# Reordering of the attention phase's opening across ScalarE, VectorE and TensorE (first keys, values, query and scores)

A Trainium2 kernel in raw Bass, reviewed for correctness before it was run.

## The reference

~~~python
import numpy as np
import jax
import jax.numpy as jnp
def _softmax(x, axis=-1):
    return jax.nn.softmax(x, axis=axis)
def _gelu(x):
    return jax.nn.gelu(x, approximate=True)
def _silu(x):
    return jax.nn.silu(x)
def _sigmoid(x):
    return jax.nn.sigmoid(x)
def _layernorm(x, axis=-1, eps=1e-05):
    m = jnp.mean(x, axis=axis, keepdims=True)
    v = jnp.var(x, axis=axis, keepdims=True)
    return (x - m) / jnp.sqrt(v + eps)
def _scatter_add(tgt, idx, src, axis=0):
    return tgt.at[idx].add(src)
def _segment_sum(src, seg, n):
    return jax.ops.segment_sum(src, seg, n)
kernel_name = 'mk_hybrid_d1_jaxref_r8_a56867'
def setup_inputs(seed: int=0):
    np.random.seed(seed)
    _w = jnp.asarray
    def _L0_attn_a_setup():
        import jax, jax.numpy as jnp
        import numpy as np
        key = jax.random.key(seed)
        k1, k2, k3, k4 = jax.random.split(key, 4)
        batch, n_channels, t = (4, 256, 256)
        n_blocks, block_size, ks = (128, 64, 16)
        n_block_row = n_channels // block_size
        x = jax.random.normal(k1, (batch, n_channels, t), dtype=jnp.float32)
        block_values = jax.random.normal(k2, (n_blocks, block_size, block_size, ks), dtype=jnp.float32) * 0.05
        cols = jax.random.randint(k3, (n_blocks,), 0, n_block_row, dtype=jnp.int32)
        rows = jax.random.randint(k4, (n_blocks,), 0, n_block_row, dtype=jnp.int32)
        return {'x': x, 'block_values': block_values, 'cols': cols, 'rows': rows}
    _L0_attn_a_in = _L0_attn_a_setup()
    def _L0_attn_b_setup():
        import jax, jax.numpy as jnp
        import numpy as np
        B, T, D_MODEL = (2, 256, 256)
        N_HEADS, N_KV_HEADS, HEAD_DIM = (16, 4, 128)
        N_REP = N_HEADS // N_KV_HEADS
        EPS = 1e-06
        def _qknorm(t, scale):
            norm = jax.lax.rsqrt(jnp.mean(t * t, axis=-1, keepdims=True) + EPS)
            return t * norm * scale
        key = jax.random.key(seed)
        ks = jax.random.split(key, 5)
        return {'x': jax.random.normal(ks[0], (B, T, D_MODEL), dtype=jnp.float32), 'Wq': jax.random.normal(ks[1], (N_HEADS * HEAD_DIM, D_MODEL), dtype=jnp.float32) * 0.02, 'Wk': jax.random.normal(ks[2], (N_KV_HEADS * HEAD_DIM, D_MODEL), dtype=jnp.float32) * 0.02, 'Wv': jax.random.normal(ks[3], (N_KV_HEADS * HEAD_DIM, D_MODEL), dtype=jnp.float32) * 0.02, 'Wo': jax.random.normal(ks[4], (D_MODEL, N_HEADS * HEAD_DIM), dtype=jnp.float32) * 0.02, 'q_scale': jnp.ones((HEAD_DIM,), dtype=jnp.float32), 'k_scale': jnp.ones((HEAD_DIM,), dtype=jnp.float32)}
    _L0_attn_b_in = _L0_attn_b_setup()
    def _L0_ffn_setup():
        import jax, jax.numpy as jnp
        import numpy as np
        from jax import lax
        H = 256
        I = 176
        E = 16
        TOP_K = 6
        IS = 2 * I
        def _swiglu(x, w13_, w2_):
            gu = x @ w13_.T
            g, u = jnp.split(gu, 2, axis=-1)
            return jax.nn.silu(g) * u @ w2_.T
        key = jax.random.key(seed)
        ks = jax.random.split(key, 6)
        return {'hidden_states': jax.random.normal(ks[0], (1, 256, H), jnp.float32), 'gate_w': jax.random.normal(ks[1], (E, H), jnp.float32) * 0.02, 'w13': jax.random.normal(ks[2], (E, 2 * I, H), jnp.float32) * 0.02, 'w2': jax.random.normal(ks[3], (E, H, I), jnp.float32) * 0.02, 'sw13': jax.random.normal(ks[4], (2 * IS, H), jnp.float32) * 0.02, 'sw2': jax.random.normal(ks[5], (H, IS), jnp.float32) * 0.02}
    _L0_ffn_in = _L0_ffn_setup()
    _d = {'L0_attn_a_x': _L0_attn_a_in['x'], 'L0_attn_a_block_values': _L0_attn_a_in['block_values'], 'L0_attn_a_cols': _L0_attn_a_in['cols'], 'L0_attn_a_rows': _L0_attn_a_in['rows'], 'L0_attn_b_Wq': _L0_attn_b_in['Wq'], 'L0_attn_b_Wk': _L0_attn_b_in['Wk'], 'L0_attn_b_Wv': _L0_attn_b_in['Wv'], 'L0_attn_b_Wo': _L0_attn_b_in['Wo'], 'L0_attn_b_q_scale': _L0_attn_b_in['q_scale'], 'L0_attn_b_k_scale': _L0_attn_b_in['k_scale'], 'L0_ffn_gate_w': _L0_ffn_in['gate_w'], 'L0_ffn_w13': _L0_ffn_in['w13'], 'L0_ffn_w2': _L0_ffn_in['w2'], 'L0_ffn_sw13': _L0_ffn_in['sw13'], 'L0_ffn_sw2': _L0_ffn_in['sw2']}
    _x0 = _d['L0_attn_a_x']
    _d['L0_attn_a_x'] = jax.random.normal(jax.random.fold_in(jax.random.key(seed), 1), (2, 512, 256), dtype=_x0.dtype)
    del _x0
    return _d
def reference(L0_attn_a_x, L0_attn_a_block_values, L0_attn_a_cols, L0_attn_a_rows, L0_attn_b_Wq, L0_attn_b_Wk, L0_attn_b_Wv, L0_attn_b_Wo, L0_attn_b_q_scale, L0_attn_b_k_scale, L0_ffn_gate_w, L0_ffn_w13, L0_ffn_w2, L0_ffn_sw13, L0_ffn_sw2):
    def _L0_attn_a_ref(x, block_values, cols, rows):
        import jax, jax.numpy as jnp
        import numpy as np
        batch, n_channels, t = x.shape
        n_blocks, bs, _, ks = block_values.shape
        n_block_row = -(-n_channels // bs)
        pad = n_block_row * bs - n_channels
        if pad > 0:
            x = jnp.pad(x, ((0, 0), (0, pad), (0, 0)))
        xb = x.reshape(batch, n_block_row, bs, t)
        x_unfold = xb[:, cols].reshape(batch, n_blocks * bs, t)
        W = block_values.reshape(n_blocks * bs, bs, ks)
        o = jax.lax.conv_general_dilated(x_unfold, W, window_strides=(1,), padding=[(ks - 1, 0)], dimension_numbers=('NCH', 'OIH', 'NCH'), feature_group_count=n_blocks)
        o = o.reshape(batch, n_blocks, bs, t)
        y = jnp.zeros((batch, n_block_row, bs, t), o.dtype).at[:, rows].add(o)
        y = y.reshape(batch, n_block_row * bs, t)
        return y[:, :n_channels, :]
    def _L0_attn_b_ref(x, Wq, Wk, Wv, Wo, q_scale, k_scale):
        import jax, jax.numpy as jnp
        import numpy as np
        B, T, D_MODEL = (2, 256, 256)
        N_HEADS, N_KV_HEADS, HEAD_DIM = (16, 4, 128)
        N_REP = N_HEADS // N_KV_HEADS
        EPS = 1e-06
        def _qknorm(t, scale):
            norm = jax.lax.rsqrt(jnp.mean(t * t, axis=-1, keepdims=True) + EPS)
            return t * norm * scale
        b, t, _ = x.shape
        q = (x @ Wq.T).reshape(b, t, N_HEADS, HEAD_DIM).transpose(0, 2, 1, 3)
        k = (x @ Wk.T).reshape(b, t, N_KV_HEADS, HEAD_DIM).transpose(0, 2, 1, 3)
        v = (x @ Wv.T).reshape(b, t, N_KV_HEADS, HEAD_DIM).transpose(0, 2, 1, 3)
        q = _qknorm(q, q_scale)
        k = _qknorm(k, k_scale)
        k = jnp.repeat(k, N_REP, axis=1)
        v = jnp.repeat(v, N_REP, axis=1)
        scale = 1.0 / np.sqrt(HEAD_DIM).astype(np.float32)
        scores = jnp.einsum('bhtd,bhsd->bhts', q, k) * scale
        causal = jnp.tril(jnp.ones((t, t), dtype=bool))
        scores = jnp.where(causal, scores, jnp.finfo(scores.dtype).min)
        attn = jax.nn.softmax(scores, axis=-1)
        out = jnp.einsum('bhts,bhsd->bhtd', attn, v)
        out = out.transpose(0, 2, 1, 3).reshape(b, t, N_HEADS * HEAD_DIM)
        return out @ Wo.T
    def _L0_ffn_ref(hidden_states, gate_w, w13, w2, sw13, sw2):
        import jax, jax.numpy as jnp
        import numpy as np
        from jax import lax
        H = 256
        I = 176
        E = 16
        TOP_K = 6
        IS = 2 * I
        def _swiglu(x, w13_, w2_):
            gu = x @ w13_.T
            g, u = jnp.split(gu, 2, axis=-1)
            return jax.nn.silu(g) * u @ w2_.T
        B, S, Hd = hidden_states.shape
        x = hidden_states.reshape(-1, Hd)
        T = x.shape[0]
        scores = jax.nn.softmax(x @ gate_w.T, axis=-1)
        topk_w, topk_ids = lax.top_k(scores, TOP_K)
        topk_w = topk_w / (topk_w.sum(-1, keepdims=True) + 1e-20)
        combine = jnp.einsum('tk,tke->te', topk_w, jax.nn.one_hot(topk_ids, E, dtype=topk_w.dtype))
        def body(acc, ew):
            w13_e, w2_e, c_e = ew
            y = _swiglu(x, w13_e, w2_e)
            return (acc + c_e[:, None] * y, None)
        out, _ = lax.scan(body, jnp.zeros_like(x), (w13, w2, combine.T))
        out = out + _swiglu(x, sw13, sw2)
        return out.reshape(B, S, Hd)
    x = L0_attn_a_x
    x = x + _L0_attn_a_ref(_layernorm(x, axis=-1), L0_attn_a_block_values, L0_attn_a_cols, L0_attn_a_rows)
    x = x + _L0_ffn_ref(_layernorm(x, axis=-1), L0_ffn_gate_w, L0_ffn_w13, L0_ffn_w2, L0_ffn_sw13, L0_ffn_sw2)
    x = x + _L0_attn_b_ref(_layernorm(x, axis=-1), L0_attn_b_Wq, L0_attn_b_Wk, L0_attn_b_Wv, L0_attn_b_Wo, L0_attn_b_q_scale, L0_attn_b_k_scale)
    x = x + _L0_ffn_ref(_layernorm(x, axis=-1), L0_ffn_gate_w, L0_ffn_w13, L0_ffn_w2, L0_ffn_sw13, L0_ffn_sw2)
    return x
_drawn_inputs = setup_inputs
def setup_inputs(seed=0):
    import zlib
    import numpy as np
    out = dict(_drawn_inputs(seed))
    spreads = {'L0_attn_b_q_scale': (1.0, 0.6), 'L0_attn_b_k_scale': (1.0, 0.6)}
    factors = {'L0_attn_b_Wq': 8.0,
     'L0_attn_b_Wk': 8.0,
     'L0_attn_b_Wv': 6.618,
     'L0_attn_b_Wo': 6.627,
     'L0_ffn_gate_w': 8.0,
     'L0_ffn_w13': 8.0,
     'L0_ffn_w2': 8.0,
     'L0_ffn_sw13': 8.0,
     'L0_ffn_sw2': 8.0}
    for name, (base, spread) in spreads.items():
        noise = np.random.default_rng([zlib.crc32(name.encode()), seed]).standard_normal(out[name].shape)
        drawn = base * np.exp(spread * noise) if base else spread * noise
        out[name] = jnp.asarray(drawn.astype(out[name].dtype))
    for name, factor in factors.items():
        out[name] = (out[name] * factor).astype(out[name].dtype)
    return out
~~~

## The kernel before

This version passed the check below.

Parts that the change does not touch are left out, as marked.

~~~python
from contextlib import ExitStack
import concourse.bass as bass
from concourse import mybir
F32 = mybir.dt.float32
F32R = mybir.dt.float32r
BF16 = mybir.dt.bfloat16
I32 = mybir.dt.int32
ALU = mybir.AluOpType
ACT = mybir.ActivationFunctionType
AX_X = mybir.AxisListType.X
P = 128
B, C, D = 2, 512, 256
NT = B * C // P
GC = C // P
KH = D // P
NBLK, BS, KS = 128, 64, 16
NCB = C // BS
NST = KS // 2
XPITCH = 272
NPE, ND = 5, 3
OB, DB, RING = 8, 8, 6
NE, EI, TOPK = 16, 176, 6
NRT = NE * EI // P
SI = 2 * EI
SHARED = (SI - 2 * P, P, P)
NSH = len(SHARED)
NTILE = NSH + NRT
HALF = B * C // 2
HT = NT // 2
NH, NKV, HD = 16, 4, 128
REP = NH // NKV
NU = B * REP
NQ = C // P
POFF = [P * (j * (j + 1) // 2) for j in range(NQ + 1)]
TOFF = [P * sum(NQ - i for i in range(k)) for k in range(NQ + 1)]
FIRST_COLS = 2 * SHARED[0] + NE
FIRST_W2 = KH * FIRST_COLS
LN_EPS = 1e-5
QK_EPS = 1e-6
MASKED = -1e30
# ... lines 41 to 73 left out
def layernorm_engines(tag, factors, banks, fillers, added, ctx, nc, cm, pm, ps):
    sb = lambda n, s, d: ctx.enter_context(nc.sbuf_tensor(f"{tag}_{n}", s, d))
# ... lines 76 to 120 left out
def conv_phase(nc, cm, pm, ps, ins, following, prefetch, first_weights):
    with ExitStack() as ctx:
        sb = lambda n, s, d: ctx.enter_context(nc.sbuf_tensor(f"cv_{n}", s, d))
        NW = NCB * NCB
        CHUNK = OB * P
        DROW = ND * BS
        NDC = NBLK // DB
# ... lines 128 to 134 left out
        NLOW = NW // 4
# ... lines 136 to 166 left out
        X = pm["X"]
        EARLY, WARM = 11, 16
        BANKS = 4
        SB = BS // OB
        LAST_ORDER = (2, 3, 0, 1)
        ZEROED = 4
        LOW_PAIRS = [(c, r) for c in range(NCB // 2) for r in range(GC // 2)]
        FIRST_BLOCKS = 14
        BANK_BLOCKS = ((5,) * 8, (5,) * 8, (6, 6, 6, 6, 6, 4, 0, 0))
        PACE = (0, 0, 2, 2, 4, 4, 6, 8)
        LAST_PACE = (0, 0, 2, 2, 4, 4, 4, 8)
# ... lines 178 to 213 left out
        def scalar(a):
            def round_input(i):
# ... lines 216 to 219 left out
                a.activation(dst(xc_hi), src, ACT.Copy).then_inc(s["xc_hi_done"], 1)
            def round_banks(st, banks=range(SB)):
                slot = st % 2
                if 0 in banks:
# ... lines 224 to 297 left out
        def vector(v):
# ... lines 299 to 312 left out
            v.tensor_scalar(any_high[:], ps[0][0:1, 0:1], 0.5, None, ALU.is_ge).then_inc(s["flag_ready"], 1)
            def low_banks(st, banks=range(SB)):
                slot = st % 2
                for q in banks:
# ... lines 317 to 326 left out
            def load_pairs(d):
                return nc.values_load_multi_w_load_instructions(
                    line_pair[0:1, d * DB:(d + 1) * DB], engines=[mybir.EngineType.DVE], min_val=0, max_val=NW - 1,
                    skip_runtime_bounds_check_because="columns and rows are numbers of channel blocks, 0 to 7 each")[1]
            def add_block(i, pairs):
                d, n = divmod(i, DB)
                if n == 0:
# ... lines 334 to 421 left out
        def tensor(t):
            t.wait_ge(s["zeros_ready"], 1)
            def open_accumulators(steps):
                for n in steps:
                    t.matmul(ps[4 + n % GC][:], zeros[:, 0:P], zeros[:], start=n < GC, stop=False)
# ... lines 427 to 432 left out
            def sum_bank(st, q):
# ... lines 434 to 440 left out
                m.then_inc(s["summed"], 1)
            def products(st, c, r, half=None, last=False):
                w, tap = pair_index(c, 2 * r), st * 2
                batch = slice(0, B) if half is None else slice(half, half + 1)
# ... lines 445 to 550 left out
def ffn_phase(nc, cm, pm, ps, ins, tag, factors, turn_banks, unfinished, prefetched, following, qkv, first_weights, ended, closing, out):
    with ExitStack() as ctx:
        sb = lambda n, s, d: ctx.enter_context(nc.sbuf_tensor(f"{tag}_{n}", s, d))
        xt_hi, xt_lo, xt_hi_done, xt_done, ln = layernorm_engines(tag, factors, [ps[i] for i in turn_banks], 2, unfinished["added"],
                                                               ctx, nc, cm, pm, ps)
        WC = KH * 2 * P
# ... lines 557 to 571 left out
        NEP = NE + 2
# ... lines 573 to 583 left out
        LOGITS, TOKEN_WEIGHTS = 0, 1
        LOGITS_COPIED, EXPONENTS = 0, 3
        SHIFTED = 2
        w_in = [cm(f"{tag}_w_in{i}") for i in range(2)]
        X = pm["X"]
# ... lines 589 to 591 left out
        A, LAST = NTILE - 2, NTILE - 1
# ... lines 593 to 903 left out
        def tensor(t):
# ... lines 905 to 918 left out
            def gate_up(n, half, m, slot, rows, reuse):
# ... lines 920 to 936 left out
                for gu, q, out_rows, w, x in products:
# ... lines 938 to 941 left out
                    if new_half and gu == 0:
                        if q < 2 * KH and q % 2 == 0:
                            t.wait_ge(xt_hi_done, KH * n + q // 2 + 1)
                        elif q >= 2 * KH:
                            t.wait_ge(xt_done, KH * n + q - 2 * KH + 1)
                    mm = t.matmul((pg, pu)[gu][half][0:out_rows, :], w, x, start=q == 0, stop=q == 3 * KH - 1)
                mm.then_inc(s["gu_ready"], 1)
            def down(n, half, m, slot, hslot, rows, first):
                if half == 0:
                    t.wait_ge(s["w2_lo_done"], m + 1)
# ... lines 952 to 961 left out
            def gate_up_set(n, half, weights, st):
# ... lines 963 to 970 left out
                mm.then_inc(s["gu_ready"], 1)
            def down_set(hslot, weights, pairs, last):
                whi, wlo = (x[:, WC:WC + D] for x in weights)
                for p, q in pairs:
# ... lines 975 to 1028 left out
def attention_phase(nc, cm, pm, ps, ins, factors, unfinished, qkv, following, prefetch, first_weights, ended):
    with ExitStack() as ctx:
        sb = lambda n, s, d: ctx.enter_context(nc.sbuf_tensor(f"at_{n}", s, d))
        xt_hi, xt_lo, xt_hi_done, xt_done, ln = layernorm_engines("at", factors, [ps[i] for i in (4, 6, 5, 7)], 3, unfinished["added"], ctx, nc, cm, pm,
                                                               ps)
        GW = (REP + 2) * HD
        wraw = sb("wraw", [P, KH * GW], F32)
        wq_hi, wq_lo, wkv_hi, wkv_lo = qkv["parts"]
        oraw = sb("oraw", [P, REP * D], F32)
        wo_hi, wo_lo = sb("wo_hi", [P, REP, D], F32R), sb("wo_lo", [P, REP, D], F32R)
        scales, kq_scale = sb("scales", [P, 2], F32), sb("kq_scale", [P, 1], F32)
        ones = pm["ones"]
        ksum, ksum_eps, krs = sb("ksum", [P, NT], F32), sb("ksum_eps", [P, NT], F32), sb("krs", [P, NT], F32)
        ksq = sb("ksq", [P, NT, HD], F32)
        kn = sb("kn", [P, NT, HD], F32)
        kt_hi, kt_lo = sb("kt_hi", [P, B, C], F32R), sb("kt_lo", [P, B, C], F32R)
        v_hi, v_lo = sb("v_hi", [P, NT, HD], F32R), sb("v_lo", [P, NT, HD], F32R)
        qt_hi, qt_lo = sb("qt_hi", [P, 2, C], F32R), sb("qt_lo", [P, 2, C], F32R)
        qsq = sb("qsq", [P, 2, C], F32)
# ... lines 1048 to 1053 left out
        s = {n: cm(f"at_{n}") for n in (
            "scale_in", "scale_ready", "o_in", "acc_free", "wo_hi_done", "wo_lo_done", "kv_ready", "ksum_done", "ksum_eps_done", "krs_done", "kn_done", "kt_ready",
            "kt_hi_done", "kt_lo_done", "v_hi_done", "v_lo_done", "q_ready", "qsq_done", "qt_hi_done", "qt_lo_done",
            "qsum_ready", "qsum_done", "qrs_done", "s_ready", "max_done", "bias_done", "exp_done", "rec_done",
            "prob_done", "pt_ready", "pt_hi_done", "pt_lo_done", "o_ready", "ot_hi_done", "ot_lo_done", "y_ready")}
        s.update(qkv["s"])
        X = pm["X"]
        S_BANK = ((0, 0), (0, P), (1, 0), (2, 0))
        QSUM_COL = 3 * P
        Q_BANK, T_BANK, O_BANK = 3, 4, 7
        Y_BANKS = {False: (4, 5, 6, 7), True: (3, 0, 6, 7)}
        KV_BANK = (3, 0, 1, 2)
        FIRST_KV_BANK, FIRST_KT_BANK, FIRST_QSUM = (0, 1, 4, 5), (2, 7), ps[6][:, 0:NQ]
        T_CUTS = (0, TOFF[1], TOFF[2], TOFF[4])
        def opening(g):
            return isinstance(g, int) and g == 0
        def kv_bank(g, q):
            return ps[FIRST_KV_BANK[q] if opening(g) else KV_BANK[q]]
        def kt_bank(g, b):
            return ps[FIRST_KT_BANK[b] if opening(g) else b]
        def qsum_bank(g, u):
            return FIRST_QSUM if opening(g) and u == 0 else ps[1][:, QSUM_COL:QSUM_COL + NQ]
        def steps_of(k):
            return (k if k < NU else None, k - 1 if 1 <= k <= NU else None, k - 2 if 2 <= k <= NU else None,
# ... lines 1078 to 1089 left out
        def scalar(a):
            def round_kv_weights(g):
                a.wait_ge(s["w_in"], g * 16 + 16)
                qkv["round_kv"](a, wraw)
            def square_keys(g, banks):
                for q in banks:
                    a.wait_ge(s["kv_ready"], g * 4 + (q + 1))
                    kv = kv_bank(g, q)[:].rearrange("p (t f) -> p t f", t=2)
                    for j in range(2):
                        tt = 2 * q + j
                        a.activation(ksq[:, tt, :], kv[:, j, 0:HD], ACT.Square, accum_out=ksum[:, tt:tt + 1])\
                         .then_inc(s["ksum_done"], 1)
            def round_values(g, banks=range(4)):
                for q in banks:
                    kv = kv_bank(g, q)[:].rearrange("p (t f) -> p t f", t=2)
                    a.activation(v_hi[:, 2 * q:2 * q + 2, :], kv[:, :, HD:2 * HD], ACT.Copy).then_inc(s["v_hi_done"], 1)
            def query(g, u):
                a.wait_ge(s["q_ready"], g * NU + (u + 1))
# ... lines 1108 to 1119 left out
            def group_steps(g, ks, last):
                for k in ks:
                    score, turn, value, ahead = steps_of(k)
                    if score is not None:
                        sl = score % 2
                        for j in reversed(range(NQ)):
# ... lines 1126 to 1131 left out
                            a.activation(prob[:, sl, POFF[j]:POFF[j + 1]], ps[bank][:, col:col + n], ACT.Exp,
                                         bias=sbias[:, sl, j:j + 1], scale=qrs[:, sl, j:j + 1],
                                         accum_out=rsum[:, sl, j:j + 1]).then_inc(s["exp_done"], 1)
                    if opening(g) and k == 0:
                        round_keys(g, 1)
                    if ahead is not None and k > 1:
# ... lines 1138 to 1143 left out
                        for c in range(3):
                            a.wait_ge(s["pt_ready"], g * 3 * NU + (3 * turn + c + 1))
                            n = T_CUTS[c + 1] - T_CUTS[c]
                            a.activation(pt_hi[:, turn % 2, T_CUTS[c]:T_CUTS[c + 1]], ps[T_BANK + c][:, 0:n], ACT.Copy)\
                             .then_inc(s["pt_hi_done"], 1)
                    if k == 1:
                        a.wait_ge(s["o_in"], g * 16 + 16)
                        a.wait_ge(s["acc_free"], g * 4 + 4)
                        a.activation(wo_hi[:].rearrange("p h d -> p (h d)"), oraw[:], ACT.Copy)\
                         .then_inc(s["wo_hi_done"], 1)
                    if k == 2 and not last:
                        round_kv_weights(g + 1)
                    if k == NU - 1 and not last:
                        qkv["round_q"](a, wraw)
            def group(g, last):
                group_steps(g, range(1, NU + 1), last)
                if not last:
                    square_keys(g + 1, (2, 3))
                else:
                    first_weights["round"](a)
                output(g, NU - 1)
                if not last:
                    round_values(g + 1)
                    open_group(g + 1)
                    group_steps(g + 1, (0,), False)
            ln["scalar"](a, (0,))
            square_keys(0, (0, 1))
            ln["scalar"](a, (1,))
            round_values(0, (0, 1))
            query(0, 0)
            a.wait_ge(s["scale_ready"], 1)
            round_keys(0, 0)
            square_keys(0, (2, 3))
            round_values(0, (2, 3))
            group_steps(0, (0,), False)
            with a.Fori(0, NKV - 1) as g:
                group(g, False)
            group(NKV - 1, True)
            a.activation(pm["spare"][:], ones[:], ACT.Silu)
        def gpsimd(p):
            def key_factors(g, batches=range(B)):
                for b in batches:
                    part = slice(b * NQ, (b + 1) * NQ)
                    p.wait_ge(s["ksum_eps_done"], g * B + (b + 1))
                    p.tensor_tensor(krs[:, part], ksum_eps[:, part], pm["minus_half"][:, part], ALU.pow)\
                     .then_inc(s["krs_done"], 1)
            def query_factor(g, u):
                p.wait_ge(s["qsum_done"], g * NU + (u + 1))
                p.tensor_tensor(qrs[:, u % 2, :], qsum[:, u % 2, :], pm["minus_half"][:, 0:NQ], ALU.pow)\
                 .then_inc(s["qrs_done"], 1)
            def behind_probabilities(g, u):
                p.wait_ge(s["prob_done"], g * NU * NQ + NQ * (u + 1))
            def low_output_weights(g, part):
                p.wait_ge(s["wo_hi_done"], g + 1)
                heads = slice(part * REP // 2, (part + 1) * REP // 2)
                cols = slice(heads.start * D, heads.stop * D)
# ... lines 1200 to 1233 left out
        def vector(v):
            def key_sums(g, b):
                v.wait_ge(s["ksum_done"], g * NT + NQ * (b + 1))
                part = slice(b * NQ, (b + 1) * NQ)
                v.tensor_scalar(ksum_eps[:, part], ksum[:, part], 1.0 / HD, QK_EPS, ALU.mult, ALU.add)\
                 .then_inc(s["ksum_eps_done"], 1)
            def normal_keys(g, b):
                v.wait_ge(s["krs_done"], g * B + (b + 1))
                for tt in range(b * NQ, (b + 1) * NQ):
                    if tt % 2 == 0:
                        v.wait_ge(s["v_hi_done"], g * 4 + (tt // 2 + 1))
                    kv = kv_bank(g, tt // 2)[:].rearrange("p (t f) -> p t f", t=2)
                    v.tensor_scalar(kn[:, tt, :], kv[:, tt % 2, 0:HD], krs[:, tt:tt + 1], None, ALU.mult)\
                     .then_inc(s["kn_done"], 1)
            def values_low(g, b):
                for q in (2 * b, 2 * b + 1):
                    kv = kv_bank(g, q)[:].rearrange("p (t f) -> p t f", t=2)
                    v.tensor_tensor(v_lo[:, 2 * q:2 * q + 2, :], kv[:, :, HD:2 * HD],
                                    v_hi[:, 2 * q:2 * q + 2, :].bitcast(F32), ALU.subtract)\
                     .then_inc(s["v_lo_done"], 1)
            def keys_and_values(g):
                for b in range(B):
                    normal_keys(g, b)
                    values_low(g, b)
            def query_low(g, u):
                v.wait_ge(s["qt_hi_done"], g * NU + (u + 1))
                v.tensor_tensor(qt_lo[:, u % 2, :], ps[Q_BANK][:], qt_hi[:, u % 2, :].bitcast(F32), ALU.subtract)\
                 .then_inc(s["qt_lo_done"], 1)
            def query_sum(g, u):
                v.wait_ge(s["qsum_ready"], g * NU + (u + 1))
                v.tensor_scalar(qsum[:, u % 2, :], qsum_bank(g, u), HD * QK_EPS, None, ALU.add)\
                 .then_inc(s["qsum_done"], 1)
            def keys_low(g, b):
                v.wait_ge(s["kt_hi_done"], g * B + (b + 1))
                v.scalar_tensor_tensor(out=kt_lo[:, b, :], in0=kt_bank(g, b)[:], scalar=kq_scale[:, 0:1],
                                       in1=kt_hi[:, b, :].bitcast(F32), op0=ALU.mult, op1=ALU.subtract)\
                 .then_inc(s["kt_lo_done"], 1)
            def open_group(g):
                for b in range(B):
                    keys_low(g, b)
                query_low(g, 0)
            def output_low(g, u):
                v.wait_ge(s["ot_hi_done"], g * NU + (u + 1))
# ... lines 1277 to 1307 left out
            def group_steps(g, ks, pending):
                for k in ks:
                    score, turn, value, ahead = steps_of(k)
                    first = opening(g) and k == 0
                    second = opening(g) and k == 1
                    if value is not None:
                        transposed_low(g, value, (0,))
                    if score is not None:
                        maxima(g, score, (3, 2))
                    if first:
                        normal_keys(g, 1)
                    if k == 1:
                        probabilities(g, 0, (2, 3))
# ... lines 1321 to 1324 left out
                    if value is not None:
                        transposed_low(g, value, (2,))
                    if first:
                        values_low(g, 1)
                    if second:
                        keys_low(g, 1)
                    if pending and k == 1:
                        add_output(v, g - 1, 3)
                    if k <= 1:
                        query_low(g, ahead)
                    if k == 0:
                        query_sum(g, ahead)
                        probabilities(g, 0, (0, 1))
                    elif k == 1:
                        tiles_ahead = 0 if second else 2
                        probabilities(g, 1, range(tiles_ahead))
                        query_sum(g, ahead)
                        probabilities(g, 1, range(tiles_ahead, NQ))
                    elif score is not None:
                        probabilities(g, score)
                    if ahead is not None and k > 1:
                        query_low(g, ahead)
                    if value is not None:
                        output_low(g, value)
                    if ahead is not None and k > 1:
                        query_sum(g, ahead)
            def group(g, last):
                group_steps(g, range(2, NU + 1), False)
# ... lines 1353 to 1356 left out
                    key_sums(g + 1, 1)
                output_low(g, NU - 1)
                if not last:
                    keys_and_values(g + 1)
                for q in range(2):
                    add_output(v, g, q, last)
                if not last:
                    open_group(g + 1)
                if last:
                    v.wait_ge(s["acc_free"], g * 4 + 6)
                    following["statistics"](v, range(HT))
                    following["variances"](v, 0)
                add_output(v, g, 2, last)
                if not last:
                    query_sum(g + 1, 0)
                    group_steps(g + 1, (0, 1), True)
                else:
                    v.wait_ge(s["acc_free"], g * 4 + 7)
                    following["statistics"](v, range(HT, NT - 2))
                    following["variances"](v, 1)
                    following["normalize"](v, 0)
                    following["normalize"](v, 1)
            ln["first_half"](v, unfinished["finish"])
            v.wait_ge(s["scale_in"], 32)
            v.tensor_tensor(kq_scale[:], scales[:, 0:1], scales[:, 1:2], ALU.mult).then_inc(s["scale_ready"], 1)
            v.sem_inc(s["acc_free"], 4)
            key_sums(0, 0)
            ln["low_half"](v, 1)
            normal_keys(0, 0)
            values_low(0, 0)
            query_low(0, 0)
            keys_low(0, 0)
            query_sum(0, 0)
            key_sums(0, 1)
            group_steps(0, (0, 1), False)
            with v.Fori(0, NKV - 1) as g:
                v.wait_ge(s["acc_free"], g * 4 + 4)
                group(g, False)
            v.wait_ge(s["acc_free"], 4 * NKV)
            group(NKV - 1, True)
        def tensor(t):
            def triple(dst, lhs, rhs, start, stop, in_opened_bank=False):
                (lh, ll), (rh, rl) = lhs, rhs
                for q, (l, r) in enumerate(((lh, rh), (ll, rh), (lh, rl))):
                    m = t.matmul(dst, l, r, start=start and q == 0, stop=stop and q == 2,
                                 skip_group_check=in_opened_bank)
                return m
            def keys_and_values(g, banks):
                for q in banks:
                    for j in range(2):
                        tok = slice((2 * q + j) * P, (2 * q + j + 1) * P)
                        for k in range(KH):
                            m = triple(kv_bank(g, q)[:, j * 2 * HD:(j + 1) * 2 * HD],
                                       (xt_hi[:, k, tok], xt_lo[:, k, tok]),
                                       (wkv_hi[:, k, :], wkv_lo[:, k, :]), k == 0, k == KH - 1)
                    m.then_inc(s["kv_ready"], 1)
            def first_keys_and_values(banks, ready, between=None):
                def products(q, k, pairs, first, last):
                    steps = [(j, x, w) for j in range(2) for x, w in pairs]
                    for n, (j, x, w) in enumerate(steps):
                        tok = slice((2 * q + j) * P, (2 * q + j + 1) * P)
                        m = t.matmul(kv_bank(0, q)[:, j * 2 * HD:(j + 1) * 2 * HD], x[:, k, tok], w[:, k, :],
                                     start=first and n == 0, stop=last and n == len(steps) - 1,
                                     skip_group_check=True)
                    return m
                for k in range(KH):
                    t.wait_ge(xt_hi_done, ready + k + 1)
                    for q in banks:
                        products(q, k, ((xt_hi, wkv_hi), (xt_hi, wkv_lo)), k == 0, False)
                if between is not None:
                    between()
                for k in range(KH):
                    t.wait_ge(xt_done, ready + k + 1)
                    for q in banks:
                        m = products(q, k, ((xt_lo, wkv_hi),), False, k == KH - 1)
                        if k == KH - 1:
                            m.then_inc(s["kv_ready"], 1)
            def first_query(low):
                tok, col = slice(0, C), slice(0, HD)
                steps = [(k, wq_hi, xt_lo) for k in range(KH)] if low else \
                        [(k, w, xt_hi) for k in range(KH) for w in (wq_hi, wq_lo)]
                for n, (k, w, x) in enumerate(steps):
                    m = t.matmul(ps[Q_BANK][:], w[:, k, col], x[:, k, tok], start=not low and n == 0,
                                 stop=low and n == len(steps) - 1)
                if low:
                    m.then_inc(s["q_ready"], 1)
            def query(g, u):
                b, h = divmod(u, REP)
                if u >= 1:
                    t.wait_ge(s["qt_lo_done"], g * NU + u)
                tok = slice(b * C, (b + 1) * C)
                col = slice(h * HD, (h + 1) * HD)
                for k in range(KH):
                    m = triple(ps[Q_BANK][:], (wq_hi[:, k, col], wq_lo[:, k, col]),
                               (xt_hi[:, k, tok], xt_lo[:, k, tok]), k == 0, k == KH - 1)
                m.then_inc(s["q_ready"], 1)
            def query_sum(g, u):
                t.wait_ge(s["qsq_done"], g * NU + (u + 1))
                if u >= 1:
                    t.wait_ge(s["exp_done"], g * NU * NQ + (NQ * (u - 1) + 2))
                for j in range(NQ):
                    m = t.matmul(qsum_bank(g, u)[:, j:j + 1], qsq[:, u % 2, j * P:(j + 1) * P],
                                 ones[:, 0:1], start=True, stop=True)
                m.then_inc(s["qsum_ready"], 1)
            def turn_keys(g, b):
                if opening(g):
                    t.wait_ge(s["kn_done"], NQ * (b + 1))
                else:
                    t.wait_ge(s["v_lo_done"], g * 4 + (2 + b))
                for j in range(NQ):
                    m = t.transpose(kt_bank(g, b)[:, j * P:(j + 1) * P], kn[:, b * NQ + j, :], pm["ident"][:])
                m.then_inc(s["kt_ready"], 1)
            def open_group(g):
                for b in range(B):
                    turn_keys(g, b)
                t.wait_ge(s["wq_lo_done"], g + 1)
                query(g, 0)
            def group_steps(g, ks, last, pending=False):
                def scores(u):
                    b, sl = u // REP, u % 2
                    def open_bank(dst, mask):
                        t.matmul(dst, pm["ident_b"][:], mask, start=True, stop=False, skip_group_check=True)
                    def diagonal(j):
                        bank, col = S_BANK[j]
                        return ps[bank][:, col + j * P:col + (j + 1) * P]
                    if u >= 1:
                        t.wait_ge(s["exp_done"], g * NU * NQ + (NQ * (u - 1) + 1))
                    open_bank(diagonal(3), pm["causal"][:])
                    t.wait_ge(s["qt_lo_done"], g * NU + (u + 1))
                    for j in reversed(range(NQ)):
                        bank, col = S_BANK[j]
                        if j == 2:
                            t.wait_ge(s["qsum_done"], g * NU + (u + 1))
                            open_bank(diagonal(2), pm["causal"][:])
                            if u >= 1:
                                t.wait_ge(s["exp_done"], g * NU * NQ + NQ * u)
                            open_bank(ps[S_BANK[0][0]][:].rearrange("p (a c) -> p a c", a=2)[:, :, 0:P],
                                      pm["causal"][:].unsqueeze(1).to_broadcast([P, 2, P]))
                        q = slice(j * P, (j + 1) * P)
                        n = P * (j + 1)
                        triple(ps[bank][:, col:col + n], (qt_hi[:, sl, q], qt_lo[:, sl, q]),
                               (kt_hi[:, b, 0:n], kt_lo[:, b, 0:n]), False, True, True).then_inc(s["s_ready"], 1)
                def transposes(u):
                    sl = u % 2
                    t.wait_ge(s["prob_done"], g * NU * NQ + NQ * (u + 1))
                    for i in range(NQ):
                        bank = T_BANK + min(i, 2)
                        if u >= 1 and i < 3:
                            t.wait_ge(s["pt_lo_done"], g * 3 * NU + (3 * (u - 1) + i + 1))
                        base = TOFF[i] - T_CUTS[min(i, 2)]
                        for j in range(i, NQ):
                            c = base + (j - i) * P
                            p0 = POFF[j] + i * P
                            m = t.transpose(ps[bank][:, c:c + P], prob[:, sl, p0:p0 + P], pm["ident"][:])
                        if i != 2:
                            m.then_inc(s["pt_ready"], 1)
                def values(u):
                    b, sl = u // REP, u % 2
                    if u >= 1:
                        t.wait_ge(s["ot_lo_done"], g * NU + u)
                    for i in range(NQ):
# ... lines 1518 to 1523 left out
                for k in ks:
# ... lines 1525 to 1543 left out
                    if k == 1:
                        t.wait_ge(s["acc_free"], g * 4 + 3)
                        t.wait_ge(s["v_lo_done"], g * 4 + 4)
                    if k == 2:
                        t.wait_ge(s["acc_free"], g * 4 + 4)
# ... lines 1549 to 1556 left out
                    if ahead is not None:
                        query_sum(g, ahead)
                if NU in ks:
                    if not last:
# ... lines 1561 to 1567 left out
            def project(g, q, last=False, tiles=(0, 1)):
                b, j0 = divmod(2 * q, NQ)
                t.wait_ge(s["ot_lo_done"], g * NU + (REP * (b + 1)))
                for j in tiles:
                    tok = slice((j0 + j) * P, (j0 + j + 1) * P)
                    for h in range(REP):
                        m = triple(ps[Y_BANKS[last][q]][:, j * D:(j + 1) * D],
                                   (ot_hi[:, b * REP + h, tok], ot_lo[:, b * REP + h, tok]),
                                   (wo_hi[:, h, :], wo_lo[:, h, :]), h == 0, h == REP - 1)
                if 1 in tiles:
                    m.then_inc(s["y_ready"], 1)
            def group(g, last):
                group_steps(g, range(2, NU + 1), last)
                t.wait_ge(s["wo_lo_done"], g * 2 + 2)
                t.wait_ge(s["pt_lo_done"], g * 3 * NU + 3 * NU)
                if last:
                    project(g, 2, last)
                    project(g, 3, last)
                else:
                    project(g, 0)
                    project(g, 1)
                    open_group(g + 1)
                    project(g, 2)
                    t.wait_ge(s["kt_lo_done"], g * B + 2 * B)
                    query_sum(g + 1, 0)
                    group_steps(g + 1, (0, 1), False, pending=True)
            ln["tensor"](t, 0)
            t.wait_ge(s["wkv_lo_done"], 1)
            t.wait_ge(s["wq_lo_done"], 1)
            first_keys_and_values((0, 1), 0, lambda: first_query(False))
            ln["tensor"](t, 1)
            first_query(True)
            first_keys_and_values((2,), KH)
            turn_keys(0, 0)
            query_sum(0, 0)
            first_keys_and_values((3,), KH)
            t.wait_ge(s["v_lo_done"], 2)
            t.wait_ge(s["kt_lo_done"], 1)
            group_steps(0, (0, 1), False)
            with t.Fori(0, NKV - 1) as g:
                group(g, False)
            group(NKV - 1, True)
    def ended_attention(e):
        e.wait_ge(s["y_ready"], 4 * NKV)
    def added(t):
        t.wait_ge(s["acc_free"], 4 * NKV + 4)
    return dict(finish=last_output, added=added), ended_attention, (sync, scalar, gpsimd, vector, tensor)
def build(nc, ins, out):
    with ExitStack() as ctx:
        cm = lambda n: ctx.enter_context(nc.semaphore(n))
        sb = lambda n, s, d: ctx.enter_context(nc.sbuf_tensor(n, s, d))
        ps = [ctx.enter_context(nc.psum_tensor(f"bank{i}", [P, 512], F32)) for i in range(8)]
        pm = {
            "X": sb("X", [P, NT, D], F32),
            "xn": sb("xn", [P, NT, D], F32),
            "ident": sb("ident", [P, P], F32),
            "ident_b": sb("ident_b", [P, P], BF16),
            "causal": sb("causal", [P, P], BF16),
            "zeros": sb("zeros", [P, B * D], BF16),
            "ones": sb("ones", [P, 1], F32),
            "stats": sb("stats", [P, NT, 6], F32),
            "moments": sb("moments", [P, NT, 2], F32),
            "var_eps": sb("var_eps", [P, NT], F32),
            "rstd": sb("rstd", [P, NT], F32),
# ... lines 1632 to 1635 left out
            "minus_half": sb("minus_half", [P, B * NCB], F32),
            "held": sb("held", [P, 4 * KH * REP * HD], F32R),
        }
        qkv = attention_weights(cm, pm)
# ... lines 1640 to 1647 left out
        def first_ffn(sp):
            rows = SHARED[0]
            sp.dma_start(pm["first_w"][:, 0:FIRST_W2], ins["sw13_0"]).then_inc(first_in, 16)
            sp.dma_start(pm["first_w"][0:rows, FIRST_W2:FIRST_W2 + D], ins["sw2"][0:rows, :]).then_inc(first_in, 16)
        prefetch = [(first_ffn, lambda e: e.wait_ge(first_in, 32)),
                    (first_ffn, lambda e: e.wait_ge(first_in, 64))]
        first = [first_ffn_weights(tag, cm, pm, prefetch[i][1]) for i, tag in enumerate(("f1", "f2"))]
        rest, ended, conv = conv_phase(nc, cm, pm, ps, ins, factors[0], prefetch[0], first[0])
        rest, ended, ffn1 = ffn_phase(nc, cm, pm, ps, ins, "f1", factors[0], (6, 7, 4, 5), rest, prefetch[0],
                                      factors[1], qkv, first[0], ended, ((0, 2), (1, 3)), None)
        rest, ended, attention = attention_phase(nc, cm, pm, ps, ins, factors[1], rest, qkv, factors[2], prefetch[1],
                                                 first[1], ended)
        rest, ended, ffn2 = ffn_phase(nc, cm, pm, ps, ins, "f2", factors[2], (4, 5, 6, 7), rest, prefetch[1],
                                      None, None, first[1], ended, ((0, 1), (2, 3)), out)
        block = ctx.enter_context(nc.Block())
        @block.sync
# ... lines 1664 to 1692 left out
def kernel(**inputs):
# ... lines 1694 to 1699 left out
    layouts = {
# ... lines 1701 to 1712 left out
        "k_scale": a["attn_b_k_scale"],
        "wqkv": np.concatenate([a["attn_b_Wq"].reshape(NKV, REP * HD, KH, P), a["attn_b_Wk"].reshape(NKV, HD, KH, P),
                                a["attn_b_Wv"].reshape(NKV, HD, KH, P)], axis=1).transpose(0, 3, 2, 1)
                .reshape(NKV, P, KH * (REP + 2) * HD),
        "wo": a["attn_b_Wo"].reshape(D, NKV, REP, HD).transpose(1, 3, 2, 0).reshape(NKV, HD, REP * D),
    }
    r0 = 0
    for m, rows in enumerate(SHARED):
        parts = [shared13[0, r0:r0 + rows], shared13[1, r0:r0 + rows]]
        if m == 0:
# ... lines 1723 to 1727 left out
    for name, value in layouts.items():
        value = np.ascontiguousarray(value)
        arrays[f"in_{name}"] = value
        ins[name] = nc.dram_tensor(f"in_{name}", value.shape, mybir.dt.from_np(value.dtype), kind="ExternalInput").ap()
    out = nc.dram_tensor("out", (B, C, D), F32, kind="ExternalOutput").ap()
# ... lines 1733 to 1735 left out
~~~

## The change

The change shortens the opening of the attention phase. Batch 0's values are rounded and its keys normalised before the second layernorm half is finished, so TensorE can turn those keys earlier. The first key and value products are split into `first_high` and `first_low`, so the products that need only `xt_hi` for both remaining banks run while VectorE is still forming `xt_lo`. The wait on `v_lo_done` moves into `scores`, just before the first bank that needs it.

~~~diff
--- before.py
+++ after.py
@@ -1167,10 +1167,10 @@
                     open_group(g + 1)
                     group_steps(g + 1, (0,), False)
             ln["scalar"](a, (0,))
             square_keys(0, (0, 1))
+            round_values(0, (0, 1))
             ln["scalar"](a, (1,))
-            round_values(0, (0, 1))
             query(0, 0)
             a.wait_ge(s["scale_ready"], 1)
             round_keys(0, 0)
             square_keys(0, (2, 3))
@@ -1380,14 +1380,14 @@
             v.wait_ge(s["scale_in"], 32)
             v.tensor_tensor(kq_scale[:], scales[:, 0:1], scales[:, 1:2], ALU.mult).then_inc(s["scale_ready"], 1)
             v.sem_inc(s["acc_free"], 4)
             key_sums(0, 0)
+            normal_keys(0, 0)
             ln["low_half"](v, 1)
-            normal_keys(0, 0)
+            query_low(0, 0)
+            query_sum(0, 0)
+            keys_low(0, 0)
             values_low(0, 0)
-            query_low(0, 0)
-            keys_low(0, 0)
-            query_sum(0, 0)
             key_sums(0, 1)
             group_steps(0, (0, 1), False)
             with v.Fori(0, NKV - 1) as g:
                 v.wait_ge(s["acc_free"], g * 4 + 4)
@@ -1409,29 +1409,27 @@
                             m = triple(kv_bank(g, q)[:, j * 2 * HD:(j + 1) * 2 * HD],
                                        (xt_hi[:, k, tok], xt_lo[:, k, tok]),
                                        (wkv_hi[:, k, :], wkv_lo[:, k, :]), k == 0, k == KH - 1)
                     m.then_inc(s["kv_ready"], 1)
-            def first_keys_and_values(banks, ready, between=None):
-                def products(q, k, pairs, first, last):
-                    steps = [(j, x, w) for j in range(2) for x, w in pairs]
-                    for n, (j, x, w) in enumerate(steps):
-                        tok = slice((2 * q + j) * P, (2 * q + j + 1) * P)
-                        m = t.matmul(kv_bank(0, q)[:, j * 2 * HD:(j + 1) * 2 * HD], x[:, k, tok], w[:, k, :],
-                                     start=first and n == 0, stop=last and n == len(steps) - 1,
-                                     skip_group_check=True)
-                    return m
+            def first_products(q, k, pairs, first, last):
+                steps = [(j, x, w) for j in range(2) for x, w in pairs]
+                for n, (j, x, w) in enumerate(steps):
+                    tok = slice((2 * q + j) * P, (2 * q + j + 1) * P)
+                    m = t.matmul(kv_bank(0, q)[:, j * 2 * HD:(j + 1) * 2 * HD], x[:, k, tok], w[:, k, :],
+                                 start=first and n == 0, stop=last and n == len(steps) - 1,
+                                 skip_group_check=True)
+                return m
+            def first_high(banks, ready):
                 for k in range(KH):
                     t.wait_ge(xt_hi_done, ready + k + 1)
                     for q in banks:
-                        products(q, k, ((xt_hi, wkv_hi), (xt_hi, wkv_lo)), k == 0, False)
-                if between is not None:
-                    between()
-                for k in range(KH):
-                    t.wait_ge(xt_done, ready + k + 1)
-                    for q in banks:
-                        m = products(q, k, ((xt_lo, wkv_hi),), False, k == KH - 1)
-                        if k == KH - 1:
-                            m.then_inc(s["kv_ready"], 1)
+                        first_products(q, k, ((xt_hi, wkv_hi), (xt_hi, wkv_lo)), k == 0, False)
+            def first_low(banks, ready):
+                for q in banks:
+                    for k in range(KH):
+                        t.wait_ge(xt_done, ready + k + 1)
+                        m = first_products(q, k, ((xt_lo, wkv_hi),), False, k == KH - 1)
+                    m.then_inc(s["kv_ready"], 1)
             def first_query(low):
                 tok, col = slice(0, C), slice(0, HD)
                 steps = [(k, wq_hi, xt_lo) for k in range(KH)] if low else \
                         [(k, w, xt_hi) for k in range(KH) for w in (wq_hi, wq_lo)]
@@ -1486,8 +1484,10 @@
                     for j in reversed(range(NQ)):
                         bank, col = S_BANK[j]
                         if j == 2:
                             t.wait_ge(s["qsum_done"], g * NU + (u + 1))
+                            if opening(g) and u == 0:
+                                t.wait_ge(s["v_lo_done"], 2)
                             open_bank(diagonal(2), pm["causal"][:])
                             if u >= 1:
                                 t.wait_ge(s["exp_done"], g * NU * NQ + NQ * u)
                             open_bank(ps[S_BANK[0][0]][:].rearrange("p (a c) -> p a c", a=2)[:, :, 0:P],
@@ -1593,16 +1593,18 @@
                     group_steps(g + 1, (0, 1), False, pending=True)
             ln["tensor"](t, 0)
             t.wait_ge(s["wkv_lo_done"], 1)
             t.wait_ge(s["wq_lo_done"], 1)
-            first_keys_and_values((0, 1), 0, lambda: first_query(False))
+            first_high((0, 1), 0)
+            first_query(False)
+            first_low((0, 1), 0)
             ln["tensor"](t, 1)
             first_query(True)
-            first_keys_and_values((2,), KH)
+            first_high((2,), KH)
             turn_keys(0, 0)
+            first_high((3,), KH)
             query_sum(0, 0)
-            first_keys_and_values((3,), KH)
-            t.wait_ge(s["v_lo_done"], 2)
+            first_low((2, 3), KH)
             t.wait_ge(s["kt_lo_done"], 1)
             group_steps(0, (0, 1), False)
             with t.Fori(0, NKV - 1) as g:
                 group(g, False)
~~~

## The check

The check is the build for the chip, then a run in the instruction-level simulator with its race detector on. The run must end, and the outputs must be finite and agree with the reference within bounds. The ways it can end:

A. it passes
B. a data race: two accesses to the same memory (SBUF, PSUM or DRAM) that nothing orders, a PSUM bank conflict among them
C. a semaphore race: a wait that different increments can meet, or an increment or clear that is not ordered with a wait and can change what the wait sees
D. deadlock or hang: instructions wait on each other for ever, whether the build finds the cycle, the simulator stops, or the run times out
E. NaN or inf turns up in an output or on the way
F. wrong values: finite, but they differ from the reference by more than the check allows
G. a read of memory that was never written or still holds another tile's data, or an access out of bounds
H. the build refuses the kernel: no space, an operand or instruction that the hardware rules do not allow, or a check of the builder such as low-precision accumulation
I. the chip stops the program with an error

## The review, before the run

**Opening bank map.** Keys and values use `FIRST_KV_BANK = (0, 1, 4, 5)`, turned keys use banks 2 and 7, the query uses bank 3 and the query sums use bank 6. The layernorm turns its input in `ps[i] for i in (4, 6, 5, 7)`. One half is 4 tiles of 128 tokens, so each k fills one bank and each half takes two. Its body is not shown. The count `KH * n + k`, and f1's closing order `((0, 2), (1, 3))`, point to half 0 in banks 4 and 6 and half 1 in banks 5 and 7.

**Least trusted: bank 5 in `first_high((3,), KH)`.** ScalarE reads half 1's turned tiles for `xt_hi`. VectorE then reads them again in `ln["low_half"](v, 1)` to form `xt_lo`, and reports on `xt_done`. Bank 5 may be overwritten only after both reads.

- Before: `first_keys_and_values((2,), KH)` ended with waits on `xt_done` up to KH + 2 = 4, so bank 5's products came after both low reads. In addition, `turn_keys(0, 0)` waited for `kn_done >= 4`, and `normal_keys(0, 0)` ran after `low_half`.
- After: TensorE runs `first_high((2,))`, `turn_keys(0, 0)`, `first_high((3,))`. The waits on that path are `xt_hi_done` up to 4, `kn_done >= 4`, and `xt_done` only up to 2 from `first_low((0, 1), 0)`.
- `xt_hi_done` covers ScalarE's read only. `kn_done` no longer helps, because `normal_keys(0, 0)` now precedes `ln["low_half"](v, 1)` on VectorE.
- The first wait on `xt_done >= 3` is in `first_low((2, 3), KH)`, after bank 5 has been cleared and overwritten by `start=True`.

Nothing orders VectorE's low read of bank 5 with TensorE's write. Both become ready at about the same event, the fourth `kn_done`. Four transposes stand in front of the write, so the values may survive in one timing, but no semaphore makes it so.

If the halves were instead split as (4, 5) and (6, 7), the same gap would move to bank 6. `query_sum(0, 0)` writes `FIRST_QSUM` behind only `qsq_done`, `kn_done` and `xt_hi_done`. Either layout has an unordered pair.

**Checked and safe.**
- Bank 4 (q = 2): under the likely map it belongs to half 0, and `first_low((0, 1), 0)` waits for `xt_done` 1 and 2 first.
- Banks 0 and 1: `square_keys` waits for `kv_ready` 1 and 2 before `round_values`. `normal_keys` waits for `v_hi_done` 1 before VectorE reads bank 0, and for 2 before it reads bank 1.
- `values_low(0, 0)` has no wait of its own, but follows those waits on the same engine.
- Scores: j = 3 writes bank 2 behind `kt_lo_done >= 1`. Banks 1 and 0 are first written at j = 2, behind the new `v_lo_done >= 2`.
- Bank 7: `turn_keys(0, 1)` needs `kn_done >= 8`, which still follows `low_half`.
- Banks 4 to 6 for probability transposes: k = 1 waits for `v_lo_done >= 4`.
- Counts: `first_low` raises `kv_ready` once per q, 2 + 2 = 4, in order. `kn_done`, `v_hi_done` and `v_lo_done` totals are unchanged, so the loop's waits hold.
- Deadlock: `normal_keys(0, 0)` needs `v_hi_done` 2, now issued before `ln["scalar"](a, (1,))`, so there is no cycle there. VectorE's `query_sum` needs TensorE's sums, which need neither `values_low` nor `key_sums(0, 1)`. GpSimd's opening order is not shown, but `query_sum` still precedes `key_sums(0, 1)`.
- Accumulation: only the first product of a bank carries `start=True`, and the later low products add in the same bank. The interleaved transposes and sums go to other banks.
- Shapes, dtypes and the set of products are unchanged; only the order of the sums may differ.

**Chances.** A 9%, B 82%, C 2%, D 2%, E 0.5%, F 3%, G 1%, H 0.5%, I 0%.

Forecast: B.

## The result

The version failed with a data race.

~~~text
PsumBankConflict: PSUM bank conflict (core 0): PE WRITE(bank5) and the earlier DVE READ(bank5) both use PSUM bank 5, partitions 0-31, and nothing orders them: the earlier instruction is DVE instruction #556 and engine PE is only synchronized with DVE instructions through #555. Two engines may not access one 2048-byte PSUM bank within the same 32-partition quadrant at the same time, reads included and whether or not their bytes overlap (here partitions 0-127 on DVE and 0-127 on PE): the bank is one single-ported RAM per partition and the hardware does not arbitrate. On trn2 the NEFF runs to completion and NRT reports TRAINIUM_NC_ERROR_TYPE_PSUM_COLLISION (NRT_EXEC_COMPLETED_WITH_ERR, code 1004), a colliding read can return corrupted data and a colliding Activation or DVE write is mostly dropped; measured for every pairing of a PE write, an Activation read or write and a DVE read or write in one block, clean across quadrants and across banks. Order the two with a semaphore wait, or put them on different banks. (neuron-cc's scheduler fences such pairs, in a pass concourse does not run; Tile serializes the accesses to each PSUM bank.)
Prior Instruction I-4152 : DVE TensorTensor wait:S[at_xt_hi_done]>=3 out=[dt.float32r@at_xt_lo_set+512:[[2048, 128], [1, 512]]] in=[dt.float32@bank5_set:[[512, 128], [1, 512]], dt.float32@at_xt_hi_set+512:[[2048, 128], [1, 512]]] op=AluOpType.subtract  update:S[at_xt_lo_done]++1
Current Instruction I-6783 :  PE Matmult wait:S[at_xt_hi_done]>=3 out=[dt.float32@bank5_set:[[512, 128], [1, 256]]] in=[dt.float32r@held_set+2048:[[4096, 128], [1, 256]], dt.float32r@at_xt_hi_set+768:[[2048, 128], [1, 128]]] start_tensor_calc=True stop_tensor_calc=False tile_size=(128, 128) tile_position=(0, 0) 
~~~

## The repair

A later version passed the same check. Against the failing version:

~~~diff
--- before.py
+++ after.py
@@ -1057,19 +1057,19 @@
             "qsum_ready", "qsum_done", "qrs_done", "s_ready", "max_done", "bias_done", "exp_done", "rec_done",
             "prob_done", "pt_ready", "pt_hi_done", "pt_lo_done", "o_ready", "ot_hi_done", "ot_lo_done", "y_ready")}
         s.update(qkv["s"])
         X = pm["X"]
         S_BANK = ((0, 0), (0, P), (1, 0), (2, 0))
         QSUM_COL = 3 * P
         Q_BANK, T_BANK, O_BANK = 3, 4, 7
         Y_BANKS = {False: (4, 5, 6, 7), True: (3, 0, 6, 7)}
         KV_BANK = (3, 0, 1, 2)
-        FIRST_KV_BANK, FIRST_KT_BANK, FIRST_QSUM = (0, 1, 4, 5), (2, 7), ps[6][:, 0:NQ]
+        FIRST_KV_BANK, FIRST_KT_BANK, FIRST_QSUM = (0, 1, 4, 6), (2, 7), ps[5][:, 0:NQ]
         T_CUTS = (0, TOFF[1], TOFF[2], TOFF[4])
         def opening(g):
             return isinstance(g, int) and g == 0
         def kv_bank(g, q):
             return ps[FIRST_KV_BANK[q] if opening(g) else KV_BANK[q]]
         def kt_bank(g, b):
             return ps[FIRST_KT_BANK[b] if opening(g) else b]
         def qsum_bank(g, u):
             return FIRST_QSUM if opening(g) and u == 0 else ps[1][:, QSUM_COL:QSUM_COL + NQ]
@@ -1525,19 +1525,19 @@
                     score, turn, value, ahead = steps_of(k)
                     if score is not None:
                         scores(score)
                     if ahead is not None:
                         query(g, ahead)
                     if pending:
                         project(g - 1, 3, tiles=(k,))
                     elif k == 0:
                         turn_keys(g, 1)
-                        keep_busy(t, pm, ps[T_BANK + 2], 2)
+                        keep_busy(t, pm, ps[T_BANK + 1], 2)
                     if k == NU - 1 and not last:
                         t.wait_ge(s["wkv_lo_done"], g + 2)
                         t.wait_ge(s["qt_lo_done"], g * NU + NU)
                         keys_and_values(g + 1, (0,))
                     if k == NU - 1 and last:
                         t.wait_ge(s["wo_lo_done"], g * 2 + 2)
                         t.wait_ge(s["qt_lo_done"], g * NU + NU)
                     if k >= NU - 1 and last:
                         project(g, 0, last, (k - (NU - 1),))
@@ -1596,18 +1596,19 @@
             t.wait_ge(s["wq_lo_done"], 1)
             first_high((0, 1), 0)
             first_query(False)
             first_low((0, 1), 0)
             ln["tensor"](t, 1)
             first_query(True)
             first_high((2,), KH)
             turn_keys(0, 0)
             first_high((3,), KH)
+            t.wait_ge(xt_done, KH + 1)
             query_sum(0, 0)
             first_low((2, 3), KH)
             t.wait_ge(s["kt_lo_done"], 1)
             group_steps(0, (0, 1), False)
             with t.Fori(0, NKV - 1) as g:
                 group(g, False)
             group(NKV - 1, True)
     def ended_attention(e):
         e.wait_ge(s["y_ready"], 4 * NKV)
~~~

## Which parts matter

Each of these was run through the same check:

- only the part of the repair at lines 1066 to 1066 (from `FIRST_KV_BANK, FIRST_KT_BANK, FIRST_QSUM = (0, 1, 4, 5), (2, 7), ps[6]`) of the failing version: failed with a data race, as before
- only the part of the repair at lines 1534 to 1534 (from `keep_busy(t, pm, ps[T_BANK + 2], 2)`) of the failing version: failed with a data race, as before
- only the part of the repair at lines 1605 to 1605 (from `query_sum(0, 0)`) of the failing version: failed with a data race, as before
- the repair without its part at lines 1066 to 1066 (from `FIRST_KV_BANK, FIRST_KT_BANK, FIRST_QSUM = (0, 1, 4, 5), (2, 7), ps[6]`) of the failing version: failed with a data race, as before
- the repair without its part at lines 1534 to 1534 (from `keep_busy(t, pm, ps[T_BANK + 2], 2)`) of the failing version: failed with a data race ("PsumBankConflict: PSUM bank conflict (core 0): DVE READ(bank6) and the earlier PE WRITE(bank6) both use PSUM bank 6, partitions 0-31, and nothing orders them: the earlier instruction is PE instruction #1902 and engine DVE is only synchronized with PE instructions through #1890. Two engines may not access one 2048-byte PSUM bank within the same 32-partition quadrant at the same time, reads included and whether or not their bytes overlap (here partitions 0-127 on PE and 0-127 on DVE): the bank is one single-ported RAM per partition and the hardware does no")
- the repair without its part at lines 1605 to 1605 (from `query_sum(0, 0)`) of the failing version: failed with a data race, as before

## Why

**The two instructions.** The earlier access is DVE `TensorTensor ... op=AluOpType.subtract`, which reads bank 5 and writes `at_xt_lo_set+512`. A row of `xt_lo` is 2048 elements (KH · NT · P = 2 · 8 · 128). Offset 512 is therefore k = 0, tokens 512 to 1023: the first low part of half 1. It waits for `at_xt_hi_done` 3 and belongs to `ln["low_half"](v, 1)`.

The later access is a PE matmul into bank 5 with `start_tensor_calc=True` and operand `at_xt_hi_set+768`. Since 768 = 6 · 128, this is token tile 6, so q = 3 and j = 0. It is the first product of `first_high((3,), KH)`, and it also waits for `at_xt_hi_done` 3, which is KH + 0 + 1.

**Why nothing orders them.** Bank 5 holds half 1's turned input for k = 0 and is also `FIRST_KV_BANK[3]`. `xt_hi_done` covers only ScalarE's read. VectorE's read is reported by the increment of `at_xt_lo_done`, which TensorE waits for as `xt_done`.

The old code had two edges from that read to the write:
- `first_keys_and_values((2,), KH)` waited for `xt_done` 3 and 4 before bank 5 was opened.
- `turn_keys(0, 0)` waited for `kn_done` 4, and `normal_keys(0, 0)` ran after `low_half`.

The change removed both. The `xt_done` waits moved into `first_low((2, 3), KH)`, which comes after `first_high((3,), KH)`. `normal_keys(0, 0)` moved in front of `ln["low_half"](v, 1)`. TensorE now arrives knowing VectorE only up to the fourth `kn_done`. That fits the message: synchronized "through #555", with the read at #556 next in line.

**The repair.** All three parts are needed. Each part alone failed, and the repair without any one part failed.
- `FIRST_KV_BANK` becomes `(0, 1, 4, 6)` and `FIRST_QSUM` becomes `ps[5]`. The q = 3 products now go to bank 6, which by the order `(4, 6, 5, 7)` held half 0's k = 1. `first_low((0, 1), 0)` has already waited for `xt_done` 2, so VectorE's read there is over. Without this part the write to bank 5 still precedes the new wait.
- `t.wait_ge(xt_done, KH + 1)` before `query_sum(0, 0)` orders the new first writer of bank 5 behind the low read, because KH + 1 = 3 is that read's increment. By the code, without it the same read of bank 5 stays unordered, with the query sums as the writer.
- `keep_busy` moves from bank 6 (`T_BANK + 2`) to bank 5 (`T_BANK + 1`). Bank 6 now holds keys and values that VectorE still reads. Without this part the run reported a DVE read of bank 6 against an earlier PE write, which fits the `keep_busy` matmuls. Bank 5 is free by then, because `scores` has waited for `qsum_done`.

This is a cure: the reuses of banks 5 and 6 described above are ordered by semaphore waits, and the version passed the check. The third part answers a conflict that the bank swap itself creates.

A smaller repair would be `t.wait_ge(xt_done, KH + 1)` before `first_high((3,), KH)`, with the banks unchanged (not run). It would hold the q = 3 products back until the low read of bank 5 is done.

**Not involved.** The earlier `round_values(0, (0, 1))`, the new order of `query_low`, `query_sum`, `keys_low` and `values_low`, and the `v_lo_done` wait moved into `scores` have no part in this conflict.

**Not settled.** The body of `layernorm_engines` is left out, so the full bank map rests on the message and the list order. For most partial runs only "a data race, as before" is given, so which pair failed there is not shown.

## On a chip

It could do harm on a chip if the accesses overlap. The tool message and the Trainium skill's page "PSUM — Partial Sum Buffer" say that the hardware does not arbitrate a TensorE write against a VectorE access to one bank and quadrant: the run ends with status 1004 and colliding reads can return wrong data. If the matmul lands before the read, the code and the message also show that `xt_lo` would be formed, at least in part, from key and value products instead of the turned input.

## The review in hindsight

The review named the cause and chose B. The deciding step was to ask, for bank 5, which semaphore reports VectorE's second read: "`xt_hi_done` covers ScalarE's read only." It then listed every wait on TensorE's new path and saw that `xt_done` reached only 2 and that `kn_done` had lost its meaning once `normal_keys(0, 0)` moved ahead of `low_half`. Comparing the edges before and after the change showed that both had gone at once.

The bank map was inferred on thin ground: f1's `((0, 2), (1, 3))` is an argument whose use is not printed. The review covered that by working out the other split too, and the message's offset 512 and wait on 3 confirm the map it preferred for bank 5.

## What to carry to other kernels

When work is reordered to start earlier, list for every reused PSUM bank all of its readers and the semaphore each one raises; a count raised by the first reader does not by itself cover a second reader on another engine. A wait may protect a bank only because of what came before its increment on the other engine, so moving the incrementing instruction can remove an edge while the wait stays in the text. When a repair moves a buffer to another bank, check every other user of both banks again, filler matmuls included: here the bank swap and the new wait, without the `keep_busy` change, raced on bank 6.
